# A change to a kernel

A Trainium2 kernel in raw Bass. Each change is traced through the code before it is run; then its result is given, and at the end why.

## The kernel

This version passes the check below. Parts that the changes do not touch are left out, as marked.

~~~python
from contextlib import ExitStack
import numpy as np
import concourse.bass as bass
from concourse import mybir
from concourse.alu_op_type import AluOpType as ALU
F32 = mybir.dt.float32
BF16 = mybir.dt.bfloat16
I32 = mybir.dt.int32
U32 = mybir.dt.uint32
ACT = mybir.ActivationFunctionType
AX = mybir.AxisListType
P = 128
# ... lines 13 to 15 left out
def build(nc, x, winT, conv_w, xprojT, dt_w, dt_b, A_log, D, woutT, norm_w, norm_b,
          gate_w, sh_gate, sh_up, sh_down, rt_gate, rt_up, rt_down, out):
    NB, L, DIM = x.shape
    DIN = winT.shape[1]
    N = A_log.shape[1]
    TAPS = conv_w.shape[1]
    KC = DIM // P
    C = DIN // P
    J = L // P
    NT = NB * J
    TOK = NB * L
    E, _, FF = rt_gate.shape
# ... lines 28 to 36 stand in the diff
    with ctx:
        def sb(name, shape, dt=F32, where=ctx):
            return where.enter_context(nc.sbuf_tensor(name, shape, dt))
        def sem(name):
            return ctx.enter_context(nc.semaphore(name))
        ps = [ctx.enter_context(nc.psum_tensor(f"bank{i}", [P, 512], F32)) for i in range(4, 8)]
# ... lines 43 to 49 stand in the diff
        zrow = sb("zrow", [P, DIM])
        carrier = sb("carrier", [P, 1])
        A = ExitStack()
        ctx.enter_context(A)
        win = sb("win", [P, KC, DIN], where=A)
        cw = sb("cw", [P, C, TAPS], where=A)
# ... lines 56 to 60 left out
        alog = sb("alog", [P, C, N], where=A)
        aneg = sb("aneg", [P, C, N], where=A)
        dcol = sb("dcol", [P, C], where=A)
        wout = sb("wout", [P, C, DIM], where=A)
# ... lines 65 to 75 stand in the diff
        tmp = sb("tmp", [P, C, L], where=A)
        yv = sb("yv", [P, C, L], where=A)
        sq = sb("sq", [P, C, L], where=A)
        bbc = [sb(f"bbc{i}", [P, L], where=A) for i in range(2)]
# ... lines 80 to 89 left out
        xnTb = sb("xnTb", [P, KC, L], where=A)
# ... lines 91 to 95 left out
        M = ctx.enter_context(ExitStack())
        wg = sb("wg", [P, E, KC, FF], where=M)
        wu = sb("wu", [P, E, KC, FF], where=M)
        wd = sb("wd", [P, E, FC, DIM], where=M)
        shg = sb("shg", [P, KC, FF], where=M)
        shu = sb("shu", [P, KC, FF], where=M)
# ... lines 102 to 107 stand in the diff
        MS.close()
        xsl = [sb(f"xsl{i}", [P, DIM], where=M) for i in range(2)]
        xsT = [sb(f"xsT{i}", [P, KC, P], where=M) for i in range(2)]
# ... lines 111 to 117 stand in the diff
        iotaEi = sb("iotaEi", [P, E], I32, where=R)
        iotaJ = sb("iotaJ", [1, SLOT_TILES], where=R)
        iotaJi = sb("iotaJi", [1, SLOT_TILES], I32, where=R)
        mx = sb("mx", [P, NT], where=R)
# ... lines 122 to 130 left out
        upper = sb("upper", [P, P], where=R)
        ones = sb("ones", [P, P], where=R)
        le = sb("le", [1, SLOT_TILES, E], where=R)
        exf = sb("exf", [1, SLOT_TILES], where=R)
# ... lines 135 to 144 stand in the diff
        setup = sem("setup")
        aexp = sem("aexp")
# ... lines 147 to 149 left out
        b_bcast = sem("b_bcast")
        c_bcast = sem("c_bcast")
        b_copied = sem("b_copied")
        decay_ready = sem("decay_ready")
        bx_ready = sem("bx_ready")
        scanned = sem("scanned")
        weighted = sem("weighted")
        summed = sem("summed")
        vf = sem("vector_front_chain")
# ... lines 159 to 167 left out
        tap_done = sem("tap_done")
        conv_done = sem("conv_done")
# ... lines 170 to 175 left out
        parts_ready = sem("parts_ready")
        dt_ready = sem("dt_ready")
        yv_done = sem("yv_done")
        ys_ready = sem("ys_ready")
        oproj_ready = sem("oproj_ready")
        ao_done = sem("ao_done")
# ... lines 182 to 184 left out
        xnT_copied = sem("xnT_copied")
        logit_ready = sem("logit_ready")
        logit_kept = sem("logit_kept")
        x1_stored = sem("x1_stored")
        xn_stored = sem("xn_stored")
        xnT_kept = sem("xnT_kept")
# ... lines 191 to 198 left out
        slot_ready = sem("slot_ready")
        ex_ready = sem("ex_ready")
# ... lines 201 to 206 stand in the diff
        s_down = sem("shared_down_ready")
        s_kept = sem("shared_kept")
# ... lines 209 to 219 left out
        gathered = [sem(f"gathered{i}") for i in range(2)]
        f_loaded = [sem(f"f_loaded{i}") for i in range(2)]
        f_chain = sem("final_chain")
        f_mv = sem("final_mv")
        f_rs = sem("final_rs")
        f_ready = sem("final_ready")
        f_stored = [sem(f"f_stored{i}") for i in range(2)]
        NCONST = 11
# ... lines 228 to 238 stand in the diff
        block = ctx.enter_context(nc.Block())
        @block.sync
        def _(sp):
# ... lines 242 to 257 left out
            sp.dma_start(xs_d.rearrange("(t p) c -> p t c", p=P),
                         zrow[:].unsqueeze(1).broadcast_to([P, SLOT_TILES, DIM])).then_inc(slots_zeroed, 16)
            def back_dma(b):
                if not (isinstance(b, int) and b == 0):
                    sp.wait_ge(x1_stored, 16 * b)
                    sp.wait_ge(xn_stored, 16 * b)
                    sp.wait_ge(xnT_kept, 16 * b)
                    sp.wait_ge(x1_ready, b)
                sp.dma_start(xres[:], pick(xb_v, b)).then_inc(xres_loaded, 16)
                sp.wait_ge(x1_ready, b + 1)
                sp.dma_start(pick(x1b_v, b), x1[:]).then_inc(x1_stored, 16)
# ... lines 269 to 275 stand in the diff
            next_x(1)
# ... lines 277 to 283 left out
            sp.wait_ge(xnT_kept, 16 * NB)
            sp.wait_ge(x1_stored, 16 * NB)
            sp.wait_ge(xn_stored, 16 * NB)
# ... lines 287 to 302 stand in the diff
            sp.wait_ge(s_act, NB * FC)
            def load_slots(s, i):
                sp.dma_start(xsl[i][:], pick(xst_v, s)).then_inc(xsl_loaded[i], 16)
            def store_slots(s, i):
                sp.wait_ge(yo_ready, s + 1)
                sp.dma_start(pick(yt_v, s), yo[i][:]).then_inc(yo_stored[i], 16)
# ... lines 309 to 315 left out
            for s in range(SLOT_TILES - 3, SLOT_TILES):
                if s + 2 < SLOT_TILES:
# ... lines 318 to 338 stand in the diff
            nc.gpsimd.memset(ident[:], 0.0).then_inc(ident_made, 1)
            pool.wait_ge(ident_made, 1)
            nc.gpsimd.affine_select(out=ident[:], in_=ident[:], compare_op=ALU.not_equal, fill=1.0, base=0,
                                    pattern=[[-1, P]], channel_multiplier=1).then_inc(ident_made, 1)
            def input_step(b, par, d):
                n = b * N + d
# ... lines 345 to 353 stand in the diff
                input_step(0, 0, d)
            with pool.Fori(1, NB - 2, 2) as b:
# ... lines 356 to 360 left out
            pool.wait_ge(xnT_kept, 16 * NB)
            pool.wait_ge(logit_kept, NB)
            pool.wait_ge(x1_stored, 16 * NB)
            pool.wait_ge(xn_stored, 16 * NB)
# ... lines 365 to 374 left out
            for t in range(NT):
                pool.wait_ge(srow_ready, t + 1)
                nc.gpsimd.indirect_dma_start(
                    out=xs_d, out_offset=bass.IndirectOffsetOnAxis(slot[:, t:t + 1].bitcast(U32), 0),
                    in_=srow[t % 2][:], in_offset=None).then_inc(scattered[t % 2], 16)
# ... lines 380 to 391 stand in the diff
                nc.scalar.preload_act_table_set("natural_log_exp_and_others")
            ln_exp_tables()
            act.wait_ge(consts, 16 * NCONST)
            nc.scalar.activation(alog[:], alog[:], ACT.Exp).then_inc(aexp, 1)
            act.wait_ge(setup, 1)
            def inv_std(i, b):
                act.wait_ge(mv_ready[i], b + 1)
                nc.scalar.activation(lnv[i][:], mv[i][:, :, 1], ACT.Ln, bias=epsc[:]).then_inc(rs_ready[i], 1)
                act.wait_ge(rs_ready[i], 2 * b + 1)
# ... lines 401 to 411 stand in the diff
                            act.wait_ge(inproj_ready, C * f)
# ... lines 413 to 432 stand in the diff
                        last = nc.scalar.activation(acc[:, c], psF[:], ACT.Identity,
                                                    scale=dtw[:, c:c + 1], bias=dtb[:, c:c + 1])
                    last.then_inc(z_done, 1)
                    act.wait_ge(z_done, f + 1)
# ... lines 437 to 442 stand in the diff
                        act.wait_ge(oproj_ready, 2 * f - 2)
                    nc.scalar.activation(yv[:], tmp[:], ACT.Identity, bias=1.0).then_inc(sf, 1)
                    act.wait_ge(sf, 4 * f + 3)
                    nc.scalar.activation(yv[:], yv[:], ACT.Identity, bias=mone[:]).then_inc(sf, 1)
                    act.wait_ge(sf, 4 * f + 4)
                    nc.scalar.activation(dt[par][:], yv[:], ACT.Ln, bias=1.0).then_inc(soft_ready, 1)
            def back(b, slot_):
# ... lines 450 to 453 left out
                if slot_ == 4:
# ... lines 455 to 461 stand in the diff
                    last.then_inc(xnT_copied, 1)
            def copy_b(n, par):
                act.wait_ge(b_bcast, n + 1)
# ... lines 465 to 495 stand in the diff
            nc.scalar.activation(score[:], mx[:], ACT.Sigmoid).then_inc(score_ready, 1)
            def sh_silu(g, c):
                u = g * FC + c
                act.wait_ge(s_up, u + 1)
                if not (isinstance(u, int) and u < 2):
                    act.wait_ge(s_act, u - 1)
                nc.scalar.activation(sg[c % 2][:], psY[:, c % 2], ACT.Silu).then_inc(s_silu, 1)
            def sh_keep(g):
                for h in range(2):
                    act.wait_ge(s_down, 2 * g + h + 1)
                    nc.scalar.activation(ysh[:, bass.ds(g * J + 2 * h, 2), :].rearrange("p a c -> p (a c)"),
# ... lines 507 to 513 stand in the diff
            sh_keep(NB - 1)
            def rt_silu(s, i):
# ... lines 516 to 518 left out
                nc.scalar.activation(sg[i][:], psY[:, i], ACT.Silu).then_inc(r_silu, 1)
            def rt_out(s, i):
# ... lines 521 to 523 left out
                nc.scalar.activation(yo[i][:], (psF, psG)[i][:, 0:DIM], ACT.Identity).then_inc(yo_ready, 1)
            act.wait_ge(s_kept, 2 * NB)
# ... lines 526 to 530 left out
            with act.Fori(2, SLOT_TILES - 2, 2) as s:
                for i in range(2):
# ... lines 533 to 535 left out
                    else:
                        rt_silu(s + 2, 0)
# ... lines 538 to 567 stand in the diff
            class Chain:
# ... lines 569 to 584 left out
            def normed(i, b, dst, src):
                dve.wait_ge(rs_ready[i], 2 * (b + 1))
                dve.wait_ge(mv_ready[i], b + 1)
                for j in range(J):
                    last = nc.vector.tensor_scalar(dst[:, j, :], src[:, j, :], mv[i][:, j, 0:1],
                                                   rstd[i][:, j:j + 1], ALU.subtract, ALU.mult)
# ... lines 591 to 621 stand in the diff
                    cf.link(f, last)
                    nc.vector.tensor_copy(parts[par][64:P], rest[64:P]).then_inc(parts_ready, 1)
# ... lines 624 to 635 stand in the diff
            def back(b, par, slot_):
                if slot_ == 0:
                    dve.wait_ge(summed, N * (b + 1))
# ... lines 639 to 643 left out
                if slot_ == 3:
                    for h in range(2):
                        dve.wait_ge(oproj_ready, 2 * b + h + 1)
# ... lines 647 to 650 left out
                    last.then_inc(ao_done, 1)
                    dve.wait_ge(ao_done, b + 1)
                    stats(2, cb, b, ao)
                if slot_ == 4:
                    dve.wait_ge(xres_loaded, 16 * (b + 1))
                    cb.link(b, normed(2, b, x1, ao))
                    nc.vector.tensor_tensor(x1[:], x1[:], xres[:], ALU.add).then_inc(x1_ready, 1)
                    dve.wait_ge(x1_ready, b + 1)
# ... lines 659 to 665 stand in the diff
            def iteration(i, par, do_front, do_back):
                for d in range(N):
# ... lines 668 to 678 stand in the diff
                    if do_front:
# ... lines 680 to 686 stand in the diff
                front(0, 0, s)
            iteration(0, 0, True, False)
            with dve.Fori(1, NB - 2, 2) as i:
# ... lines 690 to 705 left out
            dve.wait_ge(logit_kept, NB)
# ... lines 707 to 736 left out
            def scale_rows(t, i):
                dve.wait_ge(xrow_loaded[i], 8 * (t - i) + 16)
                if not (isinstance(t, int) and t < 2):
                    dve.wait_ge(scattered[i], 8 * (t - i))
                nc.vector.tensor_scalar(srow[i][:], xrow[i][:], score[:, bass.ds(t, 1)], None,
                                        ALU.mult).then_inc(srow_ready, 1)
            def sh_act(g, gp, c):
# ... lines 744 to 747 left out
                nc.vector.tensor_tensor(actS[gp][:, c], sg[c % 2][:], psY[:, 2 + c % 2], ALU.mult).then_inc(s_act, 1)
# ... lines 749 to 758 left out
            def copy_xsT(s, i):
# ... lines 760 to 762 left out
                nc.vector.tensor_copy(xsT[i][:].rearrange("p k t -> p (k t)"), psB[:, 0:KC * P]).then_inc(xsT_copied, 1)
            def rt_act(s, i):
# ... lines 765 to 767 left out
                nc.vector.tensor_tensor(actN[i][:], sg[i][:], psY[:, 2 + i], ALU.mult).then_inc(r_act, 1)
            def copy_actT(s, i):
# ... lines 770 to 772 left out
                nc.vector.tensor_copy(actT[i][:].rearrange("p k t -> p (k t)"), psC[:]).then_inc(actT_copied, 1)
            S = SLOT_TILES
            dve.wait_ge(s_down, 2 * NB)
# ... lines 776 to 787 left out
            for s in range(S - 3, S):
                if s + 2 < S:
                    copy_xsT(s + 2, s % 2)
# ... lines 791 to 824 stand in the diff
            pe.wait_ge(consts, 16 * NCONST)
            pe.wait_ge(setup, 1)
# ... lines 827 to 900 stand in the diff
                            last = nc.tensor.matmul(psF[:, j * E:(j + 1) * E], xnTb[:, k, j * P:(j + 1) * P],
                                                    gw[:, k], start=(k == 0), stop=(k == KC - 1))
                    last.then_inc(logit_ready, 1)
# ... lines 904 to 933 stand in the diff
                iteration(i + 1, 0, True, True, False)
            iteration(NB - 1, 1, False, True, True)
            for s in range(N):
                back(NB - 1, s, NB)
            pe.wait_ge(oh_ready, 1)
# ... lines 939 to 951 stand in the diff
                pe.wait_ge(s_act, (g + 1) * FC)
                for j in range(J):
                    if j % 2 == 0 and not (isinstance(g, int) and g == 0):
                        pe.wait_ge(s_kept, 2 * g + j // 2 - 1)
                    for c in range(FC):
                        last = nc.tensor.matmul((psF, psG)[j // 2][:, (j % 2) * DIM:(j % 2 + 1) * DIM],
                                                actS[gp][:, c, j * P:(j + 1) * P], shd[:, c],
                                                start=(c == 0), stop=(c == FC - 1))
# ... lines 960 to 974 stand in the diff
                pe.wait_ge(xsl_loaded[i], 8 * (s - i) + 16)
                if not (isinstance(s, int) and s == 0):
# ... lines 977 to 1011 left out
            pe.wait_ge(s_kept, 2 * NB)
# ... lines 1013 to 1067 left out
~~~

## The check

Each version is built for the chip and then run in the instruction-level simulator with its race detector on. The run must end, and the outputs must be finite and agree with the reference within bounds. A version can fail by a data race, a semaphore race, a deadlock, NaN or inf, wrong values, a read of memory that it has not written, or a refusal by the build. The simulator fills memory that was never written with NaN and refuses most reads of bytes that still belong to an earlier tile.

## Change 1, to the kernel above

~~~diff
--- before.py
+++ after.py
@@ -28,9 +28,11 @@
     FC = FF // P
     SLOT_TILES = (TOK + E * (P - 1)) // P
     CL = C * L
+    RING = 4
     G3 = 2 * N
     x1_d = nc.dram_tensor("x1_rows", (TOK, DIM), F32).ap()
     xn_d = nc.dram_tensor("xn_rows", (TOK, DIM), F32).ap()
+    xnT_d = nc.dram_tensor("xn_columns", (NB, P, KC * L), F32).ap()
     xs_d = nc.dram_tensor("slot_in", (SLOT_TILES * P, DIM), F32).ap()
     y_d = nc.dram_tensor("slot_out", (SLOT_TILES * P, DIM), F32).ap()
     ctx = ExitStack()
@@ -43,7 +45,6 @@
         psY = ctx.enter_context(nc.psum_tensor("psY", [P, C, L], F32))
         psB, psC, psF, psG = ps
         ident = sb("ident", [P, P])
-        xnT = sb("xnT", [P, KC, TOK])
         logits = sb("logits", [P, NT, E])
         epsc = sb("epsc", [P, 1])
         mone = sb("mone", [P, 1])
@@ -65,11 +66,10 @@
         nw = sb("nw", [P, KC], where=A)
         nb_ = sb("nb", [P, KC], where=A)
         gw = sb("gw", [P, KC, E], where=A)
-        self_ = sb("sel_f", [P, G3], where=A)
+        sel_f = sb("sel_f", [P, G3], where=A)
         sel = sb("sel", [P, G3], BF16, where=A)
-        decay = [sb(f"decay{i}", [P, C, L], where=A) for i in range(2)]
-        bx = [sb(f"bx{i}", [P, C, L], where=A) for i in range(2)]
-        st = [sb(f"state{i}", [P, C, L], where=A) for i in range(2)]
+        decay = [sb(f"decay{i}", [P, C, L], where=A) for i in range(RING)]
+        st = [sb(f"state{i}", [P, C, L], where=A) for i in range(RING)]
         dt = [sb(f"dt{i}", [P, C, L], where=A) for i in range(2)]
         xh = [sb(f"xh{i}", [P, C, L], where=A) for i in range(2)]
         acc = sb("acc", [P, C, L], where=A)
@@ -102,6 +102,7 @@
         shd = sb("shd", [P, FC, DIM], where=M)
         ysh = sb("ysh", [P, NT, DIM], where=M)
         sg = [sb(f"sg{i}", [P, FF], where=M) for i in range(2)]
+        xg = [sb(f"xg{i}", [P, KC, L], where=M) for i in range(2)]
         MS = ExitStack()
         ctx.enter_context(MS)
         actS = [sb(f"actS{i}", [P, FC, L], where=MS) for i in range(2)]
@@ -111,7 +112,7 @@
         actN = [sb(f"actN{i}", [P, FF], where=M) for i in range(2)]
         actT = [sb(f"actT{i}", [P, FC, P], where=M) for i in range(2)]
         yo = [sb(f"yo{i}", [P, DIM], where=M) for i in range(2)]
-        fy = [sb(f"fy{i}", [P, DIM], where=M) for i in range(2)]
+        fy = [sb(f"fy{i}", [P, 2, DIM], where=M) for i in range(2)]
         R = ctx.enter_context(ExitStack())
         rt = {n: sb(n, [P, NT, E], where=R) for n in ("oh", "cnt", "incl", "q")}
         iotaE = sb("iotaE", [P, E], where=R)
@@ -135,10 +136,11 @@
         exi = sb("exi", [1, SLOT_TILES], I32, where=R)
         xrow = [sb(f"xrow{i}", [P, DIM], where=R) for i in range(2)]
         srow = [sb(f"srow{i}", [P, DIM], where=R) for i in range(2)]
-        fst = sb("fst", [P, 2, 6], where=R)
-        fmv = sb("fmv", [P, 2, 2], where=R)
-        fln = sb("fln", [P, 2], where=R)
-        frs = sb("frs", [P, 2], where=R)
+        fx = [sb(f"fx{i}", [P, 2, DIM], where=R) for i in range(2)]
+        fst = [sb(f"fst{i}", [P, 2, 6], where=R) for i in range(2)]
+        fmv = [sb(f"fmv{i}", [P, 2, 2], where=R) for i in range(2)]
+        fln = [sb(f"fln{i}", [P, 2], where=R) for i in range(2)]
+        frs = [sb(f"frs{i}", [P, 2], where=R) for i in range(2)]
         consts = sem("consts_loaded")
         slots_zeroed = sem("slots_zeroed")
         ident_made = sem("ident_made")
@@ -201,6 +203,7 @@
         xrow_loaded = [sem(f"xrow_loaded{i}") for i in range(2)]
         srow_ready = sem("srow_ready")
         scattered = [sem(f"scattered{i}") for i in range(2)]
+        xg_loaded = [sem(f"xg_loaded{i}") for i in range(2)]
         s_up = sem("shared_up_ready")
         s_silu = sem("shared_silu")
         s_act = sem("shared_act")
@@ -228,11 +231,11 @@
         xb_v = x.rearrange("b (j p) c -> b p j c", p=P)
         x1b_v = x1_d.rearrange("(b j p) c -> b p j c", p=P, j=J)
         xnb_v = xn_d.rearrange("(b j p) c -> b p j c", p=P, j=J)
-        x1t_v = x1_d.rearrange("(t p) c -> t p c", p=P)
+        x1p_v = x1_d.rearrange("(q h p) c -> q p h c", p=P, h=2)
         xnt_v = xn_d.rearrange("(t p) c -> t p c", p=P)
         xst_v = xs_d.rearrange("(t p) c -> t p c", p=P)
         yt_v = y_d.rearrange("(t p) c -> t p c", p=P)
-        out_v = out.rearrange("b (j p) c -> (b j) p c", p=P)
+        outp_v = out.rearrange("b (q h p) c -> (b q) p h c", p=P, h=2)
         def pick(v, i):
             return v[bass.ds(i, 1)].rearrange("a p c -> p (a c)") if len(v.shape) == 3 else \
                 v[bass.ds(i, 1)].rearrange("a p j c -> p (a j) c")
@@ -269,7 +272,8 @@
                 sp.wait_ge(xn_ready, b + 1)
                 sp.dma_start(pick(xnb_v, b), xn[:]).then_inc(xn_stored, 16)
                 sp.wait_ge(xnT_copied, b + 1)
-                sp.dma_start(xnT[:, :, bass.ds(b * L, L)], xnTb[:]).then_inc(xnT_kept, 16)
+                sp.dma_start(xnT_d[bass.ds(b, 1)].rearrange("a p c -> p (a c)"),
+                             xnTb[:].rearrange("p k t -> p (k t)")).then_inc(xnT_kept, 16)
             def next_x(f):
                 sp.wait_ge(h0_ready, f)
                 sp.dma_start(xin[:], pick(xb_v, f)).then_inc(x_loaded, 16)
@@ -287,16 +291,22 @@
             sp.wait_ge(logit_kept, NB)
             for dst, src in ((shg, sh_gate), (shu, sh_up), (shd, sh_down)):
                 sp.dma_start(dst[:], src.rearrange("(k p) n -> p k n", p=P)).then_inc(sh_loaded, 16)
+            for g in (0, 1):
+                sp.dma_start(xg[g][:].rearrange("p k t -> p (k t)"), xnT_d[g]).then_inc(xg_loaded[g], 16)
             for i in range(2):
                 sp.dma_start(xrow[i][:], xnt_v[i]).then_inc(xrow_loaded[i], 16)
-            with sp.Fori(2, NT - 1, 2) as t:
-                for i in range(2):
-                    sp.wait_ge(srow_ready, t + i - 1)
-                    sp.dma_start(xrow[i][:], pick(xnt_v, t + i)).then_inc(xrow_loaded[i], 16)
             for e in range(E):
                 sp.dma_start(wg[:, e], rt_gate[e].rearrange("(k p) n -> p k n", p=P)).then_inc(rt_loaded, 16)
                 sp.dma_start(wu[:, e], rt_up[e].rearrange("(k p) n -> p k n", p=P)).then_inc(rt_loaded, 16)
                 sp.dma_start(wd[:, e], rt_down[e].rearrange("(k p) n -> p k n", p=P)).then_inc(rt_loaded, 16)
+            def load_row(t, i):
+                sp.wait_ge(srow_ready, t - 1)
+                sp.dma_start(xrow[i][:], pick(xnt_v, t)).then_inc(xrow_loaded[i], 16)
+            for t in range(2, J):
+                load_row(t, t % 2)
+            with sp.Fori(J, NT - 1, 2) as t:
+                for i in range(2):
+                    load_row(t + i, i)
             sp.wait_ge(scattered[0], 16 * (NT // 2))
             sp.wait_ge(scattered[1], 16 * (NT // 2))
             sp.wait_ge(s_kept, 2 * NB)
@@ -318,21 +328,23 @@
                     sp.wait_ge(xsT_ready, s + 1)
                     load_slots(s + 2, s % 2)
                 store_slots(s, s % 2)
-            def load_res(t, i):
-                sp.dma_start(xrow[i][:], pick(x1t_v, t)).then_inc(f_loaded[i], 16)
-            def store_out(t, i):
-                sp.wait_ge(f_ready, t + 1)
-                sp.dma_start(pick(out_v, t), srow[i][:]).then_inc(f_stored[i], 16)
+            def load_res(q, i):
+                sp.dma_start(fx[i][:], x1p_v[bass.ds(q, 1)].rearrange("a p h c -> p (a h) c")).then_inc(f_loaded[i], 16)
+            def store_out(q, i):
+                sp.wait_ge(f_ready, q + 1)
+                sp.dma_start(outp_v[bass.ds(q, 1)].rearrange("a p h c -> p (a h) c"), fx[i][:]).then_inc(f_stored[i], 16)
+            NQ = NT // 2
             load_res(0, 0)
             load_res(1, 1)
-            with sp.Fori(0, NT - 3, 2) as t:
+            with sp.Fori(0, NQ - 3, 2) as q:
                 for i in range(2):
-                    store_out(t + i, i)
-                    load_res(t + i + 2, i)
-            store_out(NT - 2, 0)
-            store_out(NT - 1, 1)
-            sp.wait_ge(f_stored[0], 16 * (NT // 2))
-            sp.wait_ge(f_stored[1], 16 * (NT // 2))
+                    store_out(q + i, i)
+                    sp.wait_ge(f_stored[i], 8 * q + 16)
+                    load_res(q + i + 2, i)
+            store_out(NQ - 2, 0)
+            store_out(NQ - 1, 1)
+            sp.wait_ge(f_stored[0], 16 * (NQ // 2))
+            sp.wait_ge(f_stored[1], 16 * (NQ // 2))
         @block.gpsimd
         def _(pool):
             nc.gpsimd.memset(zrow[:], 0.0).then_inc(zeroed, 1)
@@ -345,9 +357,9 @@
                 if d == 0:
                     pool.wait_ge(xh_ready, b + 1)
                 pool.wait_ge(b_copied, n + 1)
-                if not (isinstance(n, int) and n < 2):
-                    pool.wait_ge(scanned, n - 1)
-                nc.gpsimd.tensor_tensor(bx[d % 2][:], xh[par][:],
+                if not (isinstance(n, int) and n < RING):
+                    pool.wait_ge(summed, n - RING + 1)
+                nc.gpsimd.tensor_tensor(st[d % RING][:], xh[par][:],
                                         bbc[d % 2][:].unsqueeze(1).broadcast_to([P, C, L]),
                                         ALU.mult).then_inc(bx_ready, 1)
             for d in range(N):
@@ -380,12 +392,13 @@
             pool.wait_ge(yo_stored[0], 16 * ((SLOT_TILES + 1) // 2))
             pool.wait_ge(yo_stored[1], 16 * (SLOT_TILES // 2))
             for t in range(NT):
-                if t >= 2:
-                    pool.wait_ge(f_ready, t - 1)
+                q = t // 2
+                if t % 2 == 0 and q >= 2:
+                    pool.wait_ge(f_ready, q - 1)
                 nc.gpsimd.indirect_dma_start(
-                    out=fy[t % 2][:], out_offset=None, in_=y_d,
+                    out=fy[q % 2][:, t % 2, :], out_offset=None, in_=y_d,
                     in_offset=bass.IndirectOffsetOnAxis(slot[:, t:t + 1].bitcast(U32), 0),
-                ).then_inc(gathered[t % 2], 16)
+                ).then_inc(gathered[q % 2], 16)
         @block.scalar
         def _(act):
             def ln_exp_tables():
@@ -401,11 +414,11 @@
                 nc.scalar.activation(rstd[i][:], lnv[i][:], ACT.Exp, scale=-0.5).then_inc(rs_ready[i], 1)
             def front(f, par, slot_):
                 first = isinstance(f, int) and f == 0
-                if slot_ == 3:
+                if slot_ == 2:
                     inv_std(0, f)
+                if slot_ == 4:
+                    inv_std(1, f)
                 if slot_ == 5:
-                    inv_std(1, f)
-                if slot_ == 8:
                     for k in range(KC):
                         act.wait_ge(h1T_ready, KC * f + k + 1)
                         if k == 0 and not first:
@@ -413,20 +426,21 @@
                         last = nc.scalar.activation(hT[:, k], (psF, psG)[k][:], ACT.Identity,
                                                     scale=nw[:, k:k + 1], bias=nb_[:, k:k + 1])
                     last.then_inc(hT_ready, 1)
-                if slot_ in (9, 11):
-                    for c in (0, 1) if slot_ == 9 else (2, 3):
+                if slot_ in (6, 7):
+                    for c in (0, 1) if slot_ == 6 else (2, 3):
                         act.wait_ge(inproj_ready, C * f + c + 1)
                         if c == 0 and not first:
                             act.wait_ge(dt_ready, f)
                         nc.scalar.activation(acc[:, c], (psF, psG)[c % 2][:], ACT.Identity,
-                                             scale=cw[:, c, TAPS - 1:TAPS]).then_inc(tap_done, 1)
-                if slot_ == 12:
+                                             scale=cw[:, c, TAPS - 1:TAPS])
+                        nc.scalar.activation(sq[:, c], (psF, psG)[c % 2][:], ACT.Identity).then_inc(tap_done, 1)
+                if slot_ == 9:
                     act.wait_ge(conv_done, C * (f + 1))
                     if not (isinstance(f, int) and f < 2):
                         act.wait_ge(yv_done, f - 1)
                     nc.scalar.activation(xh[par][:], acc[:], ACT.Silu).then_inc(xh_ready, 1)
                     ln_exp_tables()
-                if slot_ == 13:
+                if slot_ == 11:
                     act.wait_ge(dtin_ready, f + 1)
                     act.wait_ge(xh_ready, f + 1)
                     for c in range(C):
@@ -437,6 +451,7 @@
                     nc.scalar.activation(tmp[:], acc[:], ACT.Abs).then_inc(sf, 1)
                     act.wait_ge(sf, 4 * f + 1)
                     nc.scalar.activation(tmp[:], tmp[:], ACT.Exp, scale=-1.0).then_inc(sf, 1)
+                if slot_ == 12:
                     act.wait_ge(sf, 4 * f + 2)
                     nc.scalar.activation(sq[:], tmp[:], ACT.Square, scale=HALF_ROOT).then_inc(sq_ready, 1)
                     if not (isinstance(f, int) and f < 2):
@@ -455,7 +470,7 @@
                     inv_std(2, b)
                 if slot_ == 5:
                     inv_std(3, b)
-                if slot_ == 6:
+                if slot_ == 8:
                     for k in range(KC):
                         act.wait_ge(xnT_ready, KC * b + k + 1)
                         last = nc.scalar.activation(xnTb[:, k], (psF, psG)[k][:], ACT.Identity)
@@ -465,31 +480,29 @@
                 if not (isinstance(n, int) and n < 2):
                     act.wait_ge(bx_ready, n - 1)
                 nc.scalar.activation(bbc[par][:], psB[:], ACT.Identity).then_inc(b_copied, 1)
-            def iteration(i, par, do_front, do_back, last):
+            def iteration(i, par, do_front, do_back):
                 for d in range(N):
                     n = i * N + d
+                    if d == 0:
+                        act.wait_ge(dt_ready, i + 1)
+                    if not (isinstance(n, int) and n < RING):
+                        act.wait_ge(scanned, n - RING + 1)
+                    for c in range(C):
+                        e = nc.scalar.activation(decay[d % RING][:, c, 1:L], dt[par][:, c, 1:L], ACT.Exp,
+                                                 scale=aneg[:, c, d:d + 1])
+                    e.then_inc(decay_ready, 1)
+                    copy_b(n, d % 2)
                     if do_back:
                         back(i - 1, d)
                     if do_front:
                         front(i + 1, 1 - par, d)
-                    if not (last and d == N - 1):
-                        copy_b(n + 1, (d + 1) % 2)
-                    if d == 0:
-                        act.wait_ge(dt_ready, i + 1)
-                    if not (isinstance(n, int) and n < 2):
-                        act.wait_ge(scanned, n - 1)
-                    for c in range(C):
-                        e = nc.scalar.activation(decay[d % 2][:, c, 1:L], dt[par][:, c, 1:L], ACT.Exp,
-                                                 scale=aneg[:, c, d:d + 1])
-                    e.then_inc(decay_ready, 1)
             for s in range(N):
                 front(0, 0, s)
-            copy_b(0, 0)
-            iteration(0, 0, True, False, False)
+            iteration(0, 0, True, False)
             with act.Fori(1, NB - 2, 2) as i:
-                iteration(i, 1, True, True, False)
-                iteration(i + 1, 0, True, True, False)
-            iteration(NB - 1, 1, False, True, True)
+                iteration(i, 1, True, True)
+                iteration(i + 1, 0, True, True)
+            iteration(NB - 1, 1, False, True)
             for s in range(N):
                 back(NB - 1, s)
             act.wait_ge(mx_ready, 1)
@@ -507,7 +520,22 @@
                                          (psF, psG)[h][:], ACT.Identity).then_inc(s_kept, 1)
             for c in range(FC):
                 sh_silu(0, c)
-            with act.Fori(1, NB) as g:
+            def load_group(g, i):
+                act.wait_ge(s_up, (g - 1) * FC)
+                act.dma_start(xg[i][:].rearrange("p k t -> p (k t)"),
+                              xnT_d[bass.ds(g, 1)].rearrange("a p c -> p (a c)")).then_inc(xg_loaded[i], 16)
+            load_group(2, 0)
+            for c in range(FC):
+                sh_silu(1, c)
+            load_group(3, 1)
+            sh_keep(0)
+            with act.Fori(2, NB - 3, 2) as g:
+                for h in range(2):
+                    for c in range(FC):
+                        sh_silu(g + h, c)
+                    load_group(g + h + 2, h)
+                    sh_keep(g + h - 1)
+            for g in (NB - 2, NB - 1):
                 for c in range(FC):
                     sh_silu(g, c)
                 sh_keep(g - 1)
@@ -538,30 +566,30 @@
                         rt_out(s + 1, 1)
             rt_out(SLOT_TILES - 1, (SLOT_TILES - 1) % 2)
             ln_exp_tables()
-            def fin(t, i):
-                act.wait_ge(f_mv, t + 1)
-                nc.scalar.activation(fln[:, i:i + 1], fmv[:, i, 1:2], ACT.Ln, bias=epsc[:]).then_inc(f_rs, 1)
-                act.wait_ge(f_rs, 2 * t + 1)
-                nc.scalar.activation(frs[:, i:i + 1], fln[:, i:i + 1], ACT.Exp, scale=-0.5).then_inc(f_rs, 1)
-            with act.Fori(0, NT - 1, 2) as t:
-                fin(t, 0)
-                fin(t + 1, 1)
+            def fin(q, i):
+                act.wait_ge(f_mv, q + 1)
+                nc.scalar.activation(fln[i][:], fmv[i][:, :, 1], ACT.Ln, bias=epsc[:]).then_inc(f_rs, 1)
+                act.wait_ge(f_rs, 2 * q + 1)
+                nc.scalar.activation(frs[i][:], fln[i][:], ACT.Exp, scale=-0.5).then_inc(f_rs, 1)
+            with act.Fori(0, NT // 2 - 1, 2) as q:
+                fin(q, 0)
+                fin(q + 1, 1)
         VF_PER = 11
         VB_PER = 3
         @block.vector
         def _(dve):
             nc.vector.memset(epsc[:], EPS)
             nc.vector.memset(mone[:], -1.0)
-            for i in range(2):
+            for i in range(RING):
                 nc.vector.memset(decay[i][:], 0.0)
             dve.wait_ge(consts, 16 * NCONST)
             nc.vector.tensor_copy(w_dt[:], xp[:, :, 0:1].broadcast_to([P, C, P]))
             for g in range(4):
                 nc.vector.tensor_copy(w_bc[:, :, g, :], xp[:, :, 1:1 + G3])
             dve.wait_ge(ident_made, 2)
-            nc.vector.tensor_tensor(self_[:], ident[:, 0:G3], ident[:, 64:64 + G3], ALU.add).then_inc(vf, 1)
+            nc.vector.tensor_tensor(sel_f[:], ident[:, 0:G3], ident[:, 64:64 + G3], ALU.add).then_inc(vf, 1)
             dve.wait_ge(vf, 1)
-            nc.vector.tensor_tensor(sel[:], self_[:], ident[:, 96:96 + G3], ALU.add)
+            nc.vector.tensor_tensor(sel[:], sel_f[:], ident[:, 96:96 + G3], ALU.add)
             dve.wait_ge(aexp, 1)
             nc.vector.tensor_scalar(aneg[:], alog[:], -1.0, None, ALU.mult).then_inc(setup, 1)
             VF0 = 1
@@ -591,31 +619,31 @@
                 return last
             def front(f, par, slot_):
                 first = isinstance(f, int) and f == 0
-                if slot_ == 2:
+                if slot_ == 1:
                     dve.wait_ge(x_loaded, 16 * (f + 1))
                     stats(0, cf, f, xin)
-                if slot_ == 4:
+                if slot_ == 3:
                     normed(0, f, h0[par], xin).then_inc(h0_ready, 1)
                     dve.wait_ge(h0_ready, f + 1)
                     stats(1, cf, f, h0[par])
-                if slot_ == 5:
+                if slot_ == 4:
                     if not first:
                         dve.wait_ge(h1T_ready, KC * f)
                     normed(1, f, h1, h0[par]).then_inc(h1_ready, 1)
-                if slot_ in (9, 11):
-                    pair = (0, 1) if slot_ == 9 else (2, 3)
+                if slot_ in (7, 8):
+                    pair = (0, 1) if slot_ == 7 else (2, 3)
                     dve.wait_ge(tap_done, C * f + pair[1] + 1)
                     for s in range(1, TAPS):
                         for c in pair:
                             last = nc.vector.scalar_tensor_tensor(
-                                out=acc[:, c, s:L], in0=(psF, psG)[c % 2][:, 0:L - s],
+                                out=acc[:, c, s:L], in0=sq[:, c, 0:L - s],
                                 scalar=cw[:, c, TAPS - 1 - s:TAPS - s], in1=acc[:, c, s:L],
                                 op0=ALU.mult, op1=ALU.add)
                             if s == TAPS - 1:
                                 last.then_inc(conv_done, 1)
                         if s < TAPS - 1:
                             cf.link(f, last)
-                if slot_ == 13:
+                if slot_ == 12:
                     dve.wait_ge(proj_ready, f + 1)
                     cf.link(f, nc.vector.tensor_copy(parts[par][:], psG[:]))
                     last = nc.vector.tensor_tensor(rest[64:P], psG[64:P, :], parts[par][64:P], ALU.subtract)
@@ -624,12 +652,13 @@
                     dve.wait_ge(parts_ready, 2 * f + 1)
                     nc.vector.tensor_tensor(parts[par][96:P], rest[96:P], parts[par][96:P],
                                             ALU.subtract).then_inc(parts_ready, 1)
-                if slot_ == 14:
+                if slot_ == 13:
                     dve.wait_ge(soft_ready, f + 1)
                     dve.wait_ge(sq_ready, f + 1)
                     cf.link(f, nc.vector.tensor_tensor(yv[:], yv[:], dt[par][:], ALU.subtract))
                     cf.link(f, nc.vector.scalar_tensor_tensor(out=yv[:], in0=yv[:], scalar=LN_MARGIN, in1=sq[:],
                                                               op0=ALU.add, op1=ALU.min))
+                if slot_ == 14:
                     cf.link(f, nc.vector.tensor_tensor(tmp[:], tmp[:], yv[:], ALU.subtract))
                     nc.vector.scalar_tensor_tensor(out=dt[par][:], in0=acc[:], scalar=0.0, in1=tmp[:],
                                                    op0=ALU.max, op1=ALU.add).then_inc(dt_ready, 1)
@@ -659,7 +688,7 @@
                     stats(3, cb, b, x1)
                 if slot_ == 5:
                     normed(3, b, xn, x1).then_inc(xn_ready, 1)
-                if slot_ == 7:
+                if slot_ == 9:
                     dve.wait_ge(logit_ready, b + 1)
                     nc.vector.tensor_copy(logits[:, bass.ds(b * J, J), :].rearrange("p j e -> p (j e)"),
                                           psF[:, 0:J * E]).then_inc(logit_kept, 1)
@@ -668,11 +697,10 @@
                     n = i * N + d
                     dve.wait_ge(decay_ready, n + 1)
                     dve.wait_ge(bx_ready, n + 1)
-                    if not (isinstance(n, int) and n < 2):
-                        dve.wait_ge(summed, n - 1)
-                    nc.vector.tensor_tensor_scan(st[d % 2][:].rearrange("p c t -> p (c t)"),
-                                                 decay[d % 2][:].rearrange("p c t -> p (c t)"),
-                                                 bx[d % 2][:].rearrange("p c t -> p (c t)"),
+                    w = st[d % RING]
+                    nc.vector.tensor_tensor_scan(w[:].rearrange("p c t -> p (c t)"),
+                                                 decay[d % RING][:].rearrange("p c t -> p (c t)"),
+                                                 w[:].rearrange("p c t -> p (c t)"),
                                                  0.0, ALU.mult, ALU.add).then_inc(scanned, 1)
                     if do_back:
                         back(i - 1, 1 - par, d)
@@ -680,7 +708,7 @@
                         front(i + 1, 1 - par, d)
                     dve.wait_ge(c_bcast, n + 1)
                     dve.wait_ge(scanned, n + 1)
-                    nc.vector.tensor_tensor(st[d % 2][:], st[d % 2][:],
+                    nc.vector.tensor_tensor(w[:], w[:],
                                             psC[:].unsqueeze(1).broadcast_to([P, C, L]),
                                             ALU.mult).then_inc(weighted, 1)
             for s in range(N):
@@ -791,34 +819,32 @@
                 copy_actT(s, s % 2)
                 if s + 1 < S:
                     rt_act(s + 1, (s + 1) % 2)
-            def fin_sum(t, i):
-                dve.wait_ge(gathered[i], 8 * (t - i) + 16)
-                nc.vector.tensor_tensor(fy[i][:], fy[i][:], ysh[:, bass.ds(t, 1), :].rearrange("p a c -> p (a c)"),
-                                        ALU.add).then_inc(f_chain, 1)
-                dve.wait_ge(f_chain, 3 * t + 1)
-                nc.vector.bn_stats(out=fst[:, i, :], in_=fy[i][:]).then_inc(f_chain, 1)
-                dve.wait_ge(f_chain, 3 * t + 2)
+            def fin_sum(q, i):
+                dve.wait_ge(gathered[i], 16 * (q - i) + 32)
+                nc.vector.tensor_tensor(fy[i][:], fy[i][:], ysh[:, bass.ds(2 * q, 2), :], ALU.add).then_inc(f_chain, 1)
+                dve.wait_ge(f_chain, 3 * q + 1)
+                for h in range(2):
+                    last = nc.vector.bn_stats(out=fst[i][:, h, :], in_=fy[i][:, h, :])
+                last.then_inc(f_chain, 1)
+                dve.wait_ge(f_chain, 3 * q + 2)
                 nc.vector.memset(carrier[:], 0.0)
-                nc.vector.bn_aggr(out=fmv[:, i, :], in_=fst[:, i, :]).then_inc(f_mv, 1)
-            def fin_out(t, i):
-                dve.wait_ge(f_rs, 2 * (t + 1))
-                dve.wait_ge(f_mv, t + 1)
-                if not (isinstance(t, int) and t < 2):
-                    dve.wait_ge(f_stored[i], 8 * (t - i))
-                nc.vector.tensor_scalar(srow[i][:], fy[i][:], fmv[:, i, 0:1], frs[:, i:i + 1],
-                                        ALU.subtract, ALU.mult).then_inc(f_chain, 1)
-                dve.wait_ge(f_chain, 3 * (t + 1))
-                dve.wait_ge(f_loaded[i], 8 * (t - i) + 16)
-                nc.vector.tensor_tensor(srow[i][:], srow[i][:], xrow[i][:], ALU.add).then_inc(f_ready, 1)
-            dve.wait_ge(scattered[0], 16 * (NT // 2))
-            dve.wait_ge(scattered[1], 16 * (NT // 2))
-            for t in (0, 1):
-                fin_sum(t, t)
-                fin_out(t, t)
-            with dve.Fori(2, NT - 1, 2) as t:
+                for h in range(2):
+                    last = nc.vector.bn_aggr(out=fmv[i][:, h, :], in_=fst[i][:, h, :])
+                last.then_inc(f_mv, 1)
+            def fin_out(q, i):
+                dve.wait_ge(f_rs, 2 * (q + 1))
+                dve.wait_ge(f_mv, q + 1)
+                for h in range(2):
+                    last = nc.vector.tensor_scalar(fy[i][:, h, :], fy[i][:, h, :], fmv[i][:, h, 0:1],
+                                                   frs[i][:, h:h + 1], ALU.subtract, ALU.mult)
+                last.then_inc(f_chain, 1)
+                dve.wait_ge(f_chain, 3 * (q + 1))
+                dve.wait_ge(f_loaded[i], 8 * (q - i) + 16)
+                nc.vector.tensor_tensor(fx[i][:], fy[i][:], fx[i][:], ALU.add).then_inc(f_ready, 1)
+            with dve.Fori(0, NT // 2 - 1, 2) as q:
                 for i in range(2):
-                    fin_sum(t + i, i)
-                    fin_out(t + i, i)
+                    fin_sum(q + i, i)
+                    fin_out(q + i, i)
         @block.tensor
         def _(pe):
             pe.wait_ge(ident_made, 2)
@@ -827,74 +853,68 @@
             def bcast_row(dst, par, r):
                 return nc.tensor.matmul(dst[:], sel[:, r:r + 1].broadcast_to([P, P]), parts[par][:],
                                         start=True, stop=True)
-            def bcast_b(n, par, d):
-                if d == 0:
-                    pe.wait_ge(parts_ready, 2 * (n // N + 1) if isinstance(n, int) else (n - 0) // 8 + 2)
-                if not (isinstance(n, int) and n == 0):
-                    pe.wait_ge(b_copied, n)
-                bcast_row(psB, par, d).then_inc(b_bcast, 1)
-            def bcast_c(n, par, d):
-                if not (isinstance(n, int) and n == 0):
-                    pe.wait_ge(weighted, n)
-                bcast_row(psC, par, N + d).then_inc(c_bcast, 1)
             def front(f, par, slot_):
                 first = isinstance(f, int) and f == 0
-                if slot_ == 7:
+                if slot_ == 4:
                     pe.wait_ge(h1_ready, f + 1)
                     if not first:
                         pe.wait_ge(z_done, f)
                         pe.wait_ge(parts_ready, 2 * f)
                     if not (isinstance(f, int) and f < 2):
-                        pe.wait_ge(logit_kept, f - 1)
-                        pe.wait_ge(xnT_copied, f - 1)
+                        pe.wait_ge(ao_done, f - 1)
                     for k in range(KC):
                         for j in range(J):
                             last = nc.tensor.transpose((psF, psG)[k][:, j * P:(j + 1) * P],
                                                        h1[:, j, k * P:(k + 1) * P], ident[:])
                         last.then_inc(h1T_ready, 1)
-                if slot_ in (8, 10):
+                if slot_ in (5, 6):
                     pe.wait_ge(hT_ready, f + 1)
-                    for c in (0, 1) if slot_ == 8 else (2, 3):
+                    for c in (0, 1) if slot_ == 5 else (2, 3):
                         if c >= 2:
-                            pe.wait_ge(conv_done, C * f + c - 1)
+                            pe.wait_ge(tap_done, C * f + c - 1)
                         for k in range(KC):
                             last = nc.tensor.matmul((psF, psG)[c % 2][:], win[:, k, c * P:(c + 1) * P], hT[:, k],
                                                     start=(k == 0), stop=(k == KC - 1))
                         last.then_inc(inproj_ready, 1)
-                if slot_ == 12:
+                if slot_ == 10:
                     pe.wait_ge(xh_ready, f + 1)
-                    pe.wait_ge(conv_done, C * (f + 1))
+                    if not (isinstance(f, int) and f < 2):
+                        pe.wait_ge(logit_kept, f - 1)
                     for c in range(C):
                         last = nc.tensor.matmul(psF[:], w_dt[:, c], xh[par][:, c], start=(c == 0), stop=(c == C - 1))
                     last.then_inc(dtin_ready, 1)
+                if slot_ == 11:
                     for c in range(C):
                         last = nc.tensor.matmul(psG[:], w_bc[:, c].rearrange("p g r -> p (g r)"), xh[par][:, c],
                                                 start=(c == 0), stop=(c == C - 1))
                     last.then_inc(proj_ready, 1)
             def back(b, slot_, fronts):
-                if slot_ == 2:
+                if slot_ in (1, 2):
                     pe.wait_ge(ys_ready, b + 1)
                     pe.wait_ge(z_done, fronts)
                     pe.wait_ge(parts_ready, 2 * fronts)
                     if isinstance(b, int) and b == NB - 1:
                         pe.wait_ge(logit_kept, b)
                         pe.wait_ge(xnT_copied, b)
-                    for j in range(J):
+                    h = slot_ - 1
+                    for j in (2 * h, 2 * h + 1):
                         for c in range(C):
-                            last = nc.tensor.matmul((psF, psG)[j // 2][:, (j % 2) * DIM:(j % 2 + 1) * DIM],
+                            last = nc.tensor.matmul((psF, psG)[h][:, (j % 2) * DIM:(j % 2 + 1) * DIM],
                                                     yv[:, c, j * P:(j + 1) * P], wout[:, c],
                                                     start=(c == 0), stop=(c == C - 1))
-                        if j % 2:
-                            last.then_inc(oproj_ready, 1)
-                if slot_ == 5:
+                    last.then_inc(oproj_ready, 1)
+                if slot_ == 7:
                     pe.wait_ge(xn_ready, b + 1)
-                    pe.wait_ge(ao_done, b + 1)
+                    if isinstance(fronts, int) and fronts == NB:
+                        pe.wait_ge(ao_done, b + 1)
+                    else:
+                        pe.wait_ge(tap_done, C * (fronts + 1))
                     for k in range(KC):
                         for j in range(J):
                             last = nc.tensor.transpose((psF, psG)[k][:, j * P:(j + 1) * P],
                                                        xn[:, j, k * P:(k + 1) * P], ident[:])
                         last.then_inc(xnT_ready, 1)
-                if slot_ == 6:
+                if slot_ == 8:
                     pe.wait_ge(xnT_copied, b + 1)
                     for j in range(J):
                         for k in range(KC):
@@ -904,30 +924,31 @@
             def iteration(i, par, do_front, do_back, last):
                 for d in range(N):
                     n = i * N + d
+                    if not (last and d >= N - 3):
+                        if d == N - 3:
+                            pe.wait_ge(parts_ready, 2 * (i + 2))
+                        pe.wait_ge(b_copied, n + 3)
+                        bcast_row(psB, par if d < N - 3 else 1 - par, (d + 3) % N).then_inc(b_bcast, 1)
+                    pe.wait_ge(weighted, n + 1)
+                    if not (last and d == N - 1):
+                        bcast_row(psC, par if d < N - 1 else 1 - par, N + (d + 1) % N).then_inc(c_bcast, 1)
                     if do_back:
                         back(i - 1, d, i + 1)
                     if do_front:
                         front(i + 1, 1 - par, d)
-                    if not (last and d >= N - 2):
-                        if d == N - 2:
-                            pe.wait_ge(parts_ready, 2 * (i + 2))
-                        pe.wait_ge(b_copied, n + 2)
-                        bcast_row(psB, par if d < N - 2 else 1 - par, (d + 2) % N).then_inc(b_bcast, 1)
-                    pe.wait_ge(weighted, n + 1)
-                    if not (last and d == N - 1):
-                        bcast_row(psC, par if d < N - 1 else 1 - par, N + (d + 1) % N).then_inc(c_bcast, 1)
                     if d == 0 and do_back:
                         pe.wait_ge(yv_done, i)
                     for c in range(C):
-                        s = nc.tensor.matmul(psY[:, c], ident[:], st[d % 2][:, c], start=(d == 0), stop=(d == N - 1))
+                        s = nc.tensor.matmul(psY[:, c], ident[:], st[d % RING][:, c], start=(d == 0), stop=(d == N - 1))
                     s.then_inc(summed, 1)
             for s in range(N):
                 front(0, 0, s)
             pe.wait_ge(parts_ready, 2)
-            bcast_row(psB, 0, 0).then_inc(b_bcast, 1)
             bcast_row(psC, 0, N).then_inc(c_bcast, 1)
-            pe.wait_ge(b_copied, 1)
-            bcast_row(psB, 0, 1).then_inc(b_bcast, 1)
+            for r in range(3):
+                if r > 0:
+                    pe.wait_ge(b_copied, r)
+                bcast_row(psB, 0, r).then_inc(b_bcast, 1)
             iteration(0, 0, True, False, False)
             with pe.Fori(1, NB - 2, 2) as i:
                 iteration(i, 1, True, True, False)
@@ -939,13 +960,15 @@
             oh = rt["oh"][:].rearrange("p t e -> p (t e)")
             nc.tensor.matmul(psB[:, 0:NT * E], upper[:], oh, start=True, stop=True).then_inc(rank_ready, 1)
             nc.tensor.matmul(psC[:, 0:NT * E], ones[:], oh, start=True, stop=True).then_inc(rank_ready, 1)
-            def sh_up_(g, c):
+            def sh_up_(g, c, i):
                 u = g * FC + c
+                if c == 0:
+                    pe.wait_ge(xg_loaded[i], 8 * (g - i) + 16)
                 if not (isinstance(u, int) and u < 2):
                     pe.wait_ge(s_act, u - 1)
                 for w, bank in ((shg, psY[:, c % 2]), (shu, psY[:, 2 + c % 2])):
                     for k in range(KC):
-                        last = nc.tensor.matmul(bank, w[:, k, c * P:(c + 1) * P], xnT[:, k, bass.ds(g * L, L)],
+                        last = nc.tensor.matmul(bank, w[:, k, c * P:(c + 1) * P], xg[i][:, k],
                                                 start=(k == 0), stop=(k == KC - 1))
                 last.then_inc(s_up, 1)
             def sh_down_(g, gp):
@@ -960,15 +983,14 @@
                     if j % 2:
                         last.then_inc(s_down, 1)
             pe.wait_ge(sh_loaded, 48)
-            pe.wait_ge(xnT_kept, 16 * NB)
             for g in (0, 1):
                 for c in range(FC):
-                    sh_up_(g, c)
+                    sh_up_(g, c, g)
             sh_down_(0, 0)
             with pe.Fori(2, NB - 1, 2) as g:
                 for h in range(2):
                     for c in range(FC):
-                        sh_up_(g + h, c)
+                        sh_up_(g + h, c, h)
                     sh_down_(g + h - 1, 1 - h)
             sh_down_(NB - 1, 1)
             def xsT_(s, i):
~~~

### Trace

1. The diff, in order.
- Setup: RING = 4; xnT becomes the DRAM tensor xnT_d; `sel_f` is a rename; decay and st go to four buffers and bx goes.
- Later phases: xg, fx, and fy with pairs of tiles; per-slot fst/fmv/fln/frs; semaphore xg_loaded; paired DRAM views.
- SP: xnT_d stores, xg loads, row loads moved, pairwise final loads and stores.
- Pool: the product goes straight into st[d % 4] after `summed`; gathers fill fy halves.
- ACT: front slots become 2, 4, 5, 6/7, 9, 11, 12; sq holds a copy of the in-projection; the iteration now runs decay(n), copy_b(n), back, front. The shared phase loads xg.
- DVE: front slots 1, 3, 4, 7/8, 12, 13, 14; in-place scan; paired final.
- PE: front slots 4, 5/6, 10, 11; back slots 1/2, 7, 8; the psB broadcast runs three rows ahead and stands at the start of a step; the shared phase reads xg.

2. Space. Per partition, decay and st gain four [C, L] tiles and bx loses two, a net gain of two: with L = 512 and C = 4, 2 * 8192 = 16384 B. Against that, `xnT` of KC * TOK * 4 bytes is gone. NB is not printed, so the total cannot be formed, and nothing here points at an overflow.

3. Prologue, front(0). Does sq get read before it is written? ACT slots 6 and 7 write acc[:, c], then sq[:, c] with `.then_inc(tap_done, 1)`; DVE waits `tap_done, C * f + pair[1] + 1` and reads `sq[:, c, 0:L - s]`. ScalarE is strict FIFO by the Trainium skill's page on ScalarE/TensorE queues, and the acc write stands ahead of the incremented one. PE reuses psF for c = 2 after `tap_done` 1, the increment on the second ACT read of c = 0, with the first read ahead of it. The Square into sq at slot 12 follows ACT's wait on conv_done C at slot 9. These places close.

4. Ring accesses. Pool at n = 4 writes st[0] after `summed` 1, so PE's read of state 0 is finished. DVE scans st[n % 4] after `bx_ready` n + 1 and `decay_ready` n + 1. ACT at n = 4 rewrites decay[0] after `scanned` 1. copy_b(n) rewrites bbc[n % 2] after `bx_ready` n - 1, which covers product n - 2. The ring is ordered.

5. Broadcast lead, start. PE's prologue issues row 0; row 1 after `b_copied` 1; row 2 after `b_copied` 2. ACT makes b_copied 1 in step 0 and 2 in step 1; fronts at slots 0 and 1 are empty on ACT. No cycle there.

6. Broadcast lead inside iteration(0, 0, True, False, False). PE's first action in step n is `pe.wait_ge(b_copied, n + 3)`. The only increment is in copy_b, called in ACT step n as `copy_b(n, d % 2)`, giving n + 1. So PE step n cannot pass its first wait until ACT step n + 2 has reached copy_b, which stands after ACT's fronts of steps n and n + 1. Can those fronts always finish without PE's step n? By hand:
- n = 0: PE wants 3, from ACT step 2; ACT fronts 0 and 1 are empty.
- n = 1: PE wants 4, from ACT step 3; ACT front 2 is inv_std(0, 1), fed by DVE slot 1, which needs x_loaded and scan 1.
- n = 2: PE wants 5, from ACT step 4; ACT front 3 is empty.
- n = 3: PE wants 6, from ACT step 5; ACT front 4 is inv_std(1, 1), fed by DVE slot 3. DVE reaches step 3 once step 2 has `c_bcast` 3, which PE issued in step 1. This passes.
- n = 4: PE wants 7, from ACT step 6. Before it, ACT step 5 runs front(1, 1, 5).

7. What does ACT slot 5 wait for? `act.wait_ge(h1T_ready, KC * f + k + 1)` with f = 1, k = 0 asks for KC + 1. The semaphore is incremented only by PE's slot 4, `last.then_inc(h1T_ready, 1)` once per k; front(0) in the prologue left it at exactly KC. The next increment is PE's front(1, 1, 4) in step 4.

8. Where is that front on PE? In iteration at d = 4 the order is: wait `b_copied` 7, broadcast row 7 into psB, wait `weighted` 5, broadcast psC, back, then `front(i + 1, 1 - par, d)`. The transposes stand behind the wait on `b_copied` 7. Is the guard `if not (last and d >= N - 3)` able to skip it? `last` is False in the first iteration, so no. N is at least 15 by the slot numbers used, so d = 4 is an ordinary step.

9. Can anything else raise b_copied to 7? After ACT step 5's own copy_b(5), which precedes its front, the count is 6. The old `copy_b(0, 0)` ahead of the iterations and the old `copy_b(n + 1, ...)` have been removed, so no extra copy exists. ACT executes its stream in order and remains at slot 5. The cycle is therefore: PE step 4 waits for copy_b(6); copy_b(6) is behind ACT slot 5; slot 5 waits for the transposes; the transposes are behind PE's wait. DVE and Pool provide neither semaphore. No timing choice avoids it.

10. The same distance occurs at ACT slot 6, which wants inproj_ready from PE slot 5, so the problem is not a single odd slot. Remaining changes lie later in time: the final pair counts, for example gathered 16 * (q - i) + 32 giving 32 at q = 0 and 64 at q = 2, match two gathers of 16 per pair. The xg counts, 16 at g = 0 and 32 at g = 2, match one load per group. Neither phase is reached.

11. Weighing. The accesses made before step 4 of iteration 0 are ordered by the printed waits. The circular wait between PE's `b_copied` 7 and ACT's `h1T_ready` KC + 1 is met on every schedule, in the first iteration, before any output. The forecast is a deadlock.

Verdict before the run: it deadlocks (chance of passing: 3 in 100).

### Result

The version deadlocked.

~~~text
DeadlockException: Deadlock detected!
simulate(): machine quiescent with 9 timeline(s) still parked — deadlock:
  Core 0: ACT waits for PE, PE waits for ACT.
  The program has branches, so an instruction said to be still to come may never run.
  Core 0: ACT is stuck at I-941 (EventSemaphore, just before kernel.py:426): h1T_ready (Sem129) is 2 and must be >= 3. PE I-3545 (Matmult, kernel.py:867) would add 1, but comes 6 instructions after I-3536, where PE is stuck; 5 more instructions would add to it.
  Core 0: PE is stuck at I-3536 (Matmult, kernel.py:854): b_copied (Sem110) is 6 and must be >= 7. ACT I-952 (Activation, kernel.py:482) would add 1, but comes 8 instructions after I-941, where ACT is stuck; 57 more instructions would add to it.
  Core 0: PL is stuck at I-319 (EventSemaphore, just before kernel.py:362): b_copied (Sem110) is 6 and must be >= 7. ACT I-952 (Activation, kernel.py:482) would add 1, but comes 8 instructions after I-941, where ACT is stuck; 57 more instructions would add to it.
  Core 0: SP is stuck at I-72 (DMACopy, kernel.py:271): x1_ready (Sem146) is 0 and must be >= 1. DVE I-2394 (TensorTensor, kernel.py:686) would add 1, but comes 140 instructions after I-2167, where DVE is stuck; 3 more instructions would add to it.
  Core 0: DVE is stuck at I-2167 (EventSemaphore, just before kernel.py:711): c_bcast (Sem109) is 5 and must be >= 6. PE I-3538 (Matmult, kernel.py:854) would add 1, but comes 1 instruction after I-3536, where PE is stuck; 58 more instructions would add to it.
~~~

## Trying a fix

Steps 6 to 9 found this cycle: PE I-3536 needs `b_copied` 7 but has 6; ACT I-941 needs `h1T_ready` 3 but has 2. Moving the three-ahead psB broadcast behind PE's back, front and `summed` work frees ACT and retains the lead.

~~~diff
--- before.py
+++ after.py
@@ -925,9 +925,4 @@
                 for d in range(N):
                     n = i * N + d
-                    if not (last and d >= N - 3):
-                        if d == N - 3:
-                            pe.wait_ge(parts_ready, 2 * (i + 2))
-                        pe.wait_ge(b_copied, n + 3)
-                        bcast_row(psB, par if d < N - 3 else 1 - par, (d + 3) % N).then_inc(b_bcast, 1)
                     pe.wait_ge(weighted, n + 1)
                     if not (last and d == N - 1):
@@ -942,4 +937,9 @@
                         s = nc.tensor.matmul(psY[:, c], ident[:], st[d % RING][:, c], start=(d == 0), stop=(d == N - 1))
                     s.then_inc(summed, 1)
+                    if not (last and d >= N - 3):
+                        if d == N - 3:
+                            pe.wait_ge(parts_ready, 2 * (i + 2))
+                        pe.wait_ge(b_copied, n + 3)
+                        bcast_row(psB, par if d < N - 3 else 1 - par, (d + 3) % N).then_inc(b_bcast, 1)
             for s in range(N):
                 front(0, 0, s)
~~~

At the end of step n, PE has supplied the work of slot n, which ACT needs through slot n + 1 before `copy_b(n + 2)`. Placing the wait after `summed` also covers the turn of an iteration, where DVE's back slot 0 waits for that count. Buffer indices and counts stay the same. The risk is an unprinted wait in ACT's early back slots, or a hidden fault in the unreached shared and final phases; the printed counts there agree. Chance of passing: 84 in 100.

The patched version passed the check.

The run confirms that the patched version ends and that its outputs agree, including the phases the first failure hid; it was not run on a chip. The patch cures the fault: PE hands over its slot's work before it waits for the later copy, which also settles ACT slot 6. It gives up the broadcast's place at the start of a step; the three-row lead and the four-buffer ring stay.

## Why change 1 failed

Each engine passes its waits in stream order, as the code shows. Before the change the psB broadcast stood behind PE's back and front and waited for n + 2, a copy that ACT made in its own step n. A chip has the same semaphores and streams, so it would hang too (not run). The Trainium skill's page on debugging hangs lists an unsatisfiable set of semaphore waits as a usual cause.

The trace in hindsight. Steps 6 to 9 decided it, and the message bears them out; `h1T_ready` at 2 after one front also shows that KC is 2, and `c_bcast` at 5 is one from the prologue and four from steps 0 to 3. Step 2 left the space total open; the failing version was built and simulated, which settles that it fits. Step 10 names the same distance at ACT slot 6, where PE's slot 5 would stand behind a wait for 8; in the patched version that wait follows the front.

To carry over. When a wait is moved earlier in an engine's stream, its count is raised, or the increment that supplies it is moved later, find which step of the other engine supplies the count, list everything that engine must finish first, and check that none of it is fed, directly or through a third engine, by work standing behind that wait.
